# A change to a kernel

A Trainium2 kernel in Tile for eight cores. Each change is traced through the code before it is run; then its result is given, and at the end why.

## The inputs

From the reference program:

~~~python
kernel_name = 'mk_flamingo_gated_d1_seqx_r2_72094f'
~~~

The reference program's inputs, by name, type and shape, before any split over the cores:

~~~text
x: bfloat16 [8, 512, 512]
ctx_1024: bfloat16 [8, 120, 512]
g_xattn: bfloat16 [1]
g_ffn: bfloat16 [1]
L0_xattn_Wq: bfloat16 [512, 512]
L0_xattn_bq: bfloat16 [512]
L0_xattn_Wk: bfloat16 [512, 512]
L0_xattn_bk: bfloat16 [512]
L0_xattn_Wv: bfloat16 [512, 512]
L0_xattn_bv: bfloat16 [512]
L0_xattn_We: bfloat16 [8, 512, 512]
L0_xattn_be: bfloat16 [8, 512]
L0_xattn_Wo: bfloat16 [512, 512]
L0_xattn_bo: bfloat16 [512]
L0_ffn_w_gate: bfloat16 [512, 8]
L0_ffn_w_expert: bfloat16 [512, 512]
L0_ffn_b_expert: bfloat16 [512]
~~~

## The kernel

This version passes the check below.

~~~python
import concourse.bass as bass
import concourse.tile as tile
from concourse import mybir
from concourse import libnrt
from concourse.libnrt import PhysicalAddress
ALU = mybir.AluOpType
AF = mybir.ActivationFunctionType
AX = mybir.AxisListType
BF = mybir.dt.bfloat16
F32 = mybir.dt.float32
ALL = ("core_a", "core_b", "hbm")
D = 512
NK = 120
H = 16
CAP = 100
EPS = 1e-5
SCALE = 1.0 / (32.0 ** 0.5)
def input_shard_spec():
    return {
        "x": (ALL, None, None),
        "ctx_1024": (ALL, None, None),
        "L0_xattn_We": (None, None, ALL),
    }
def _target(arm, rank):
    lg = arm.logical - arm.logical % 8 + rank
    return PhysicalAddress.from_phys(libnrt.logical_to_physical_core_id(lg, arm.node_id_4))
def _engines(arm, dst):
    fab = libnrt.fabric_of("TRN2")
    return fab.get_dma_mask(arm.pa.rid, int(arm.pa.se_id), dst.rid, int(dst.se_id))
def _split_engines(arm):
    left = list(range(16))
    reach = {}
    for r in range(8):
        m = _engines(arm, _target(arm, r))
        reach[r] = [e for e in range(16) if m >> e & 1]
    masks = {}
    for r in sorted(range(8), key=lambda r: len(reach[r])):
        mine = [e for e in left if e in reach[r]][:2]
        assert len(mine) == 2
        for e in mine:
            left.remove(e)
        masks[r] = (1 << mine[0]) | (1 << mine[1])
    return masks
def _arrivals(arm, rank):
    src = _target(arm, rank)
    m = libnrt.fabric_of("TRN2").get_dma_mask(src.rid, int(src.se_id), arm.pa.rid, int(arm.pa.se_id))
    return bin(m).count("1")
def kernel(tc: tile.TileContext, ins: dict, outs: list) -> None:
    nc = tc.nc
    out = outs[0]
    out_v = out.rearrange("b (j p) d -> p b j d", p=128)
    ET = mybir.EngineType
    PE, ACT, DVE, POOL, SP = nc.tensor, nc.scalar, nc.vector, nc.gpsimd, nc.sync
    GROUPS = [list(range(8))]
    GW = D + 9
    NS = 2 + 3 + 7
    with (
        tc.sbuf_pool(name="const", bufs=1) as cp,
        tc.sbuf_pool(name="rot", bufs=2) as rp,
        tc.psum_pool(name="psE", bufs=4) as psE,
        tc.psum_pool(name="psS", bufs=2) as psS,
        tc.psum_pool(name="psM", bufs=2) as psM,
        tc.manual_schedule(engines={ET.PE, ET.Activation, ET.DVE, ET.Pool, ET.SP}),
    ):
        WG = cp.tile([128, 4, GW], BF, name="WG")
        cnt_all = cp.tile([32, 32], BF, name="cnt_all")
        gath = cp.tile([128, 8, 4, D], BF, name="gath")
        gfin = cp.tile([128, 8, 4, D], BF, name="gfin")
        cc_cm = tc.collective(replica_groups=GROUPS, shared_outs=[WG[:], cnt_all[:], gath[:], gfin[:]], sems=NS)
        cc = cc_cm.__enter__()
        s_wg, s_cnt = cc.sems[0:2]
        s_x1 = cc.sems[2:5]
        s_fin = [None] + list(cc.sems[5:12])
        def T(shape, dt, name):
            return cp.tile(shape, dt, name=name)
        xs = T([128, 4, D], BF, "xs")
        xv = ins["x"].rearrange("b (j p) d -> p (b j) d", p=128)
        def load_w(name, eng):
            t = T([128, 4, D], BF, "sb_" + name)
            eng.dma_start(out=t[:], in_=ins[name].rearrange("(c p) d -> p c d", p=128))
            return t
        SP.dma_start(out=xs[:, 0:2, :], in_=xv[:, 0:2, :])
        SP.dma_start(out=xs[:, 2:4, :], in_=xv[:, 2:4, :])
        Wq = load_w("L0_xattn_Wq", SP)
        Wes = T([128, 8, 4, 64], BF, "Wes")
        SP.dma_start(out=Wes[:], in_=ins["L0_xattn_We"].rearrange("e (p q) d -> p e q d", q=4))
        Wo = load_w("L0_xattn_Wo", SP)
        ctx = T([NK, D], BF, "ctx")
        SP.dma_start(out=ctx[:], in_=ins["ctx_1024"].rearrange("b k d -> (b k) d"))
        Wk = load_w("L0_xattn_Wk", SP)
        Wv = load_w("L0_xattn_Wv", SP)
        bv_bc = T([NK, D], BF, "bv_bc")
        SP.dma_start(out=bv_bc[:], in_=ins["L0_xattn_bv"][:].unsqueeze(0).to_broadcast([NK, D]))
        Wx = load_w("L0_ffn_w_expert", SP)
        gg = T([128, 2], BF, "gg")
        ACT.dma_start(out=gg[:, 0:1], in_=ins["g_xattn"][:].unsqueeze(0).to_broadcast([128, 1]))
        ACT.dma_start(out=gg[:, 1:2], in_=ins["g_ffn"][:].unsqueeze(0).to_broadcast([128, 1]))
        be = T([8, D], BF, "be")
        ACT.dma_start(out=be[:], in_=ins["L0_xattn_be"][:, :])
        bqk = T([12, 128], BF, "bqk")
        ACT.dma_start(out=bqk[0:4, :], in_=ins["L0_xattn_bo"].rearrange("(c p) -> c p", p=128))
        ACT.dma_start(out=bqk[4:8, :], in_=ins["L0_xattn_bq"].rearrange("(c p) -> c p", p=128))
        ACT.dma_start(out=bqk[8:12, :], in_=ins["L0_xattn_bk"].rearrange("(c p) -> c p", p=128))
        ones = T([128, 128], BF, "ones")
        wz = T([128, D], BF, "wz")
        DVE.memset(ones[:], 1.0)
        DVE.memset(wz[:], 0.0)
        ident = T([128, 128], BF, "ident")
        POOL.affine_select(out=ident[:], in_=ones[:], pattern=[[-1, 128]], compare_op=ALU.is_equal,
                           fill=0.0, base=0, channel_multiplier=1)
        Wg9 = T([128, 4, 9], BF, "Wg9")
        POOL.memset(Wg9[:], 1.0 / 512)
        POOL.dma_start(out=Wg9[:, :, 0:8], in_=ins["L0_ffn_w_gate"].rearrange("(c p) e -> p c e", p=128))
        bo_row = T([1, D], BF, "bo_row")
        POOL.dma_start(out=bo_row[:], in_=ins["L0_xattn_bo"][:].unsqueeze(0))
        nhalf = T([128, 4], F32, "nhalf")
        phalf = T([128, 4], F32, "phalf")
        POOL.memset(nhalf[:], -0.5)
        POOL.memset(phalf[:], 0.5)
        nsel = T([128, 4, 128], BF, "nsel")
        nsel0 = T([128, 4, 4], BF, "nsel0")
        neg16 = T([128, 4, 4], BF, "neg16")
        DVE.memset(neg16[:], -1.0)
        POOL.affine_select(out=nsel0[:], in_=neg16[:], pattern=[[-32, 4], [-1, 4]], compare_op=ALU.is_equal,
                           fill=0.0, base=0, channel_multiplier=1)
        nsel1 = T([128, 4], F32, "nsel1")
        KT = T([128, 4, 128], BF, "KT")
        DVE.memset(KT[:], 0.0)
        V = T([NK, H, 33], BF, "V")
        DVE.memset(V[:], 1.0)
        negone = T([128, 128], BF, "negone")
        DVE.memset(negone[:], -1.0)
        L32 = T([128, 32], BF, "L32")
        DVE.memset(L32[:], 0.0)
        DVE.memset(L32[:, 0:1], -1.0)
        eight = T([1, 128], BF, "eight")
        DVE.memset(eight[:], 8.0)
        def keep_warm(n, pool=psM, tag="M"):
            warm = pool.tile([128, D], F32, name="warm", tag=tag)
            for _ in range(n):
                PE.matmul(warm[:], lhsT=ones[:], rhs=wz[:], start=True, stop=True)
        keep_warm(9)
        tg = T([128, 2], F32, "tg")
        ACT.activation(out=tg[:], in_=gg[:], func=AF.Tanh)
        tg8 = T([128, 1], F32, "tg8")
        ACT.mul(tg8[:], tg[:, 0:1], 0.125)
        def transposes(dst, src, evacs, strided=False):
            for half in range(2):
                ps = psE.tile([128, 2, D], BF, name="tp", tag="E")
                for k in range(2):
                    c = half * 2 + k
                    for o in range(4):
                        s = src[:, o, c::4] if strided else src[:, o, c * 128:(c + 1) * 128]
                        PE.transpose(ps[:, k, o * 128:(o + 1) * 128], s, ident[:])
                if evacs[half] is ACT:
                    ACT.copy(dst[:, half * 2:half * 2 + 2, :], ps[:])
                else:
                    evacs[half].tensor_copy(dst[:, half * 2:half * 2 + 2, :], ps[:])
        st1 = T([128, 4, 6], F32, "st1")
        mv1 = T([128, 4, 2], F32, "mv1")
        rs1 = T([128, 4], F32, "rs1")
        xn = T([128, 4, D], BF, "xn")
        for j in range(4):
            DVE.bn_stats(out=st1[:, j, :], in_=xs[:, j, :])
        for j in range(4):
            DVE.bn_aggr(out=mv1[:, j, :], in_=st1[:, j, :])
        DVE.tensor_scalar(out=rs1[:], in0=mv1[:, :, 1], scalar1=EPS, scalar2=None, op0=ALU.add)
        DVE.tensor_reduce(out=nsel1[:].unsqueeze(2), in_=nsel0[:].rearrange("p i c -> p c i"), axis=AX.X, op=ALU.add)
        POOL.tensor_tensor(out=rs1[:], in0=rs1[:], in1=nhalf[:], op=ALU.pow)
        nmx = T([128, 4, 128], BF, "nmx")
        POOL.memset(nmx[:], 0.0)
        POOL.tensor_copy(nsel[:], nsel1[:].unsqueeze(2).to_broadcast([128, 4, 128]))
        Sx = T([128, 4, 128], BF, "Sx")
        POOL.memset(Sx[:], 0.0)
        wgt8 = T([128, 8], F32, "wgt8")
        for e in range(8):
            POOL.memset(wgt8[:, e:e + 1], float(8 - e))
        bemb = T([128, 4, 128], BF, "bemb")
        cvTb = T([128, 4, 128], BF, "cvTb")
        WqT = T([128, 4, D], BF, "WqT")
        transposes(WqT, Wq, [ACT, ACT])
        wem = psS.tile([128, 4, 65], F32, name="wem", tag="S")
        for e in range(8):
            PE.matmul(wem[:, :, 0:64], lhsT=ident[:], rhs=Wes[:, e], start=(e == 0), stop=(e == 7))
        for q in range(4):
            PE.matmul(wem[:, q, 64:65], lhsT=be[:, q::4], rhs=ones[0:8, 0:1], start=True, stop=True)
        Wem = T([128, 4, 65], BF, "Wem")
        for j in range(4):
            DVE.tensor_scalar(out=xn[:, j, :], in0=xs[:, j, :], scalar1=mv1[:, j, 0:1], scalar2=rs1[:, j:j + 1],
                              op0=ALU.subtract, op1=ALU.mult)
        ACT.copy(Wem[:], wem[:])
        bT = psS.tile([128, 12], BF, name="bT", tag="S")
        PE.transpose(bT[:], bqk[:], ident[0:12, 0:12])
        xnT = T([128, 4, D], BF, "xnT")
        transposes(xnT, xn, [ACT, DVE])
        bT_s = T([128, 12], F32, "bT_s")
        DVE.tensor_copy(bT_s[:], bT[:])
        WoT = T([128, 4, D], BF, "WoT")
        transposes(WoT, Wo, [ACT, DVE], strided=True)
        bo_t = T([128, 4], F32, "bo_t")
        DVE.tensor_scalar(out=bo_t[:], in0=bT_s[:, 0:4], scalar1=tg[:, 0:1], scalar2=None, op0=ALU.mult)
        QT = T([128, 4, D], BF, "QT")
        def q_proj(c):
            ps = psM.tile([128, D], F32, name="q_ps", tag="M")
            for dc in range(4):
                PE.matmul(ps[:], lhsT=WqT[:, dc, c * 128:(c + 1) * 128], rhs=xnT[:, dc, :], start=(dc == 0), stop=(dc == 3))
            ACT.activation(out=QT[:, c, :], in_=ps[:], func=AF.Identity, bias=bT_s[:, 4 + c:5 + c], scale=1.0)
        q_proj(0)
        ctxT = T([128, 4, NK], BF, "ctxT")
        cps = psS.tile([128, 4, NK], BF, name="cps", tag="S")
        for c in range(4):
            PE.transpose(cps[:, c, :], ctx[:, c * 128:(c + 1) * 128], ident[0:NK, 0:NK])
        DVE.tensor_copy(ctxT[:], cps[:])
        q_proj(1)
        WkT = T([128, 4, D], BF, "WkT")
        transposes(WkT, Wk, [DVE, DVE])
        q_proj(2)
        k_ps = psS.tile([128, 4, NK], F32, name="k_ps", tag="S")
        for c in range(4):
            for dc in range(4):
                PE.matmul(k_ps[:, c, :], lhsT=WkT[:, dc, c * 128:(c + 1) * 128], rhs=ctxT[:, dc, :],
                          start=(dc == 0), stop=(dc == 3))
        DVE.tensor_tensor(out=KT[:, :, 0:NK], in0=k_ps[:], in1=bT_s[:, 8:12].unsqueeze(2).to_broadcast([128, 4, NK]), op=ALU.add)
        q_proj(3)
        WvT = T([128, 4, D], BF, "WvT")
        transposes(WvT, Wv, [DVE, ACT])
        nmT = T([128, 4, 128], BF, "nmT")
        JS = [slice(j * 128, (j + 1) * 128) for j in range(4)]
        ST, PT, OP, ON, OTs, X1T, YP = {}, {}, {}, {}, {}, {}, {}
        def scores(j, part, pool, tag):
            ss = {i: pool.tile([128, 4, NK], F32, name="s_ps", tag=tag) for i in part}
            for c in range(4):
                for i in part:
                    PE.matmul(ss[i][:, c, :], lhsT=QT[32 * i:32 * i + 32, c, JS[j]], rhs=KT[32 * i:32 * i + 32, c, 0:NK],
                              start=True, stop=True)
            for i in part:
                DVE.tensor_reduce(out=nmx[:, j, 32 * i:32 * i + 4].unsqueeze(2), in_=ss[i][:], axis=AX.X, op=ALU.max)
        def maxT(j):
            ps = psS.tile([128, 128], BF, name="m_ps", tag="S")
            PE.transpose(ps[:], nmx[:, j, :], ident[:])
            ACT.copy(nmT[:, j, :], ps[:])
        def scoresT_a(j):
            st = [psE.tile([128, 4, 128], F32, name="st_ps", tag="E") for _ in range(4)]
            for c in range(4):
                for i in range(4):
                    PE.matmul(st[i][:, c, :], lhsT=KT[32 * i:32 * i + 32, c, :], rhs=QT[32 * i:32 * i + 32, c, JS[j]],
                              start=(c == 0), stop=False)
            maxT(j)
            ST[j] = st
            PT[j] = rp.tile([NK, 4, 4, 128], BF, name="PT")
        def scoresT_b(j):
            for c in range(4):
                for i in range(4):
                    PE.matmul(ST[j][i][:, c, :], lhsT=nsel[32 * i:32 * i + 4, c, :], rhs=nmT[32 * i:32 * i + 4, j, :],
                              start=False, stop=(c == 3))
        def exps(j, i):
            ACT.activation(out=PT[j][:, i], in_=ST[j][i][0:NK], func=AF.Exp, scale=SCALE)
        def attn_out(j):
            on = rp.tile([128, 4, 4, 32], BF, name="On")
            for hh in range(2):
                ps = psM.tile([128, 8, 33], F32, name="o_ps", tag="M")
                for k in range(8):
                    c, i = hh * 2 + k // 4, k % 4
                    PE.matmul(ps[:, k, :], lhsT=PT[j][:, i, c, :], rhs=V[:, 4 * c + i, :], start=True, stop=True)
                rec = rp.tile([128, 8, 1], F32, name="rec")
                DVE.reciprocal(rec[:], ps[:, :, 32:33])
                DVE.tensor_tensor(out=on[:, hh * 2:hh * 2 + 2].rearrange("p c i d -> p (c i) d"), in0=ps[:, :, 0:32],
                                  in1=rec[:].to_broadcast([128, 8, 32]), op=ALU.mult)
            ON[j] = on
        def attn_outT(j):
            ps = psM.tile([128, 4, 128], BF, name="ot_ps", tag="M")
            for c in range(4):
                PE.transpose(ps[:, c, :], ON[j][:, c].rearrange("p i d -> p (i d)"), ident[:])
            ot = rp.tile([128, 4, 128], BF, name="OT")
            ACT.copy(ot[:], ps[:])
            OTs[j] = ot
        x1 = T([128, 4, D], BF, "x1")
        lgr = T([128, 4, 9], F32, "lgr")
        ssq = T([128, 4], F32, "ssq")
        msq = T([128, 4], F32, "msq")
        rs2 = T([128, 4], F32, "rs2")
        ve2 = T([128, 4], F32, "ve2")
        def logits(j):
            ps = psS.tile([128, 9], F32, name="gl_ps", tag="S")
            for c in range(4):
                PE.matmul(ps[:], lhsT=xT[:, c, JS[j]], rhs=Wg9[:, c, :], start=(c == 0), stop=False)
            for c in range(4):
                PE.matmul(ps[:], lhsT=OTs[j][:, c, :], rhs=WG[:, c, D:GW], start=False, stop=(c == 3))
            DVE.tensor_tensor(out=lgr[:, j, :], in0=ps[:], in1=gcs[:, 1, :], op=ALU.add)
            POOL.tensor_copy(Sx[:, j, 0::32], lgr[:, j, 8:9].to_broadcast([128, 4]))
        def x1_mm(j):
            ps = psM.tile([128, D], F32, name="x1_ps", tag="M")
            for c in range(4):
                PE.matmul(ps[:], lhsT=OTs[j][:, c, :], rhs=WG[:, c, 0:D], start=(c == 0), stop=(c == 3))
            return ps
        def x1_add(j, ps):
            DVE.tensor_add(x1[:, j, :], ps[:], xb[:, j, :])
        def x1_sq(j):
            junk = rp.tile([128, D], BF, name="junk")
            ACT.activation(out=junk[:], in_=x1[:, j, :], func=AF.Square, accum_out=ssq[:, j:j + 1])
        def x1_var(j):
            js = slice(j, j + 1)
            POOL.tensor_tensor(out=msq[:, js], in0=lgr[:, j, 8:9], in1=lgr[:, j, 8:9], op=ALU.mult)
            POOL.tensor_scalar(out=ve2[:, js], in0=ssq[:, js], scalar1=1.0 / D, scalar2=EPS, op0=ALU.mult, op1=ALU.add)
            POOL.tensor_tensor(out=ve2[:, js], in0=ve2[:, js], in1=msq[:, js], op=ALU.subtract)
            POOL.tensor_tensor(out=rs2[:, js], in0=ve2[:, js], in1=nhalf[:, 0:1], op=ALU.pow)
            POOL.tensor_tensor(out=Sx[:, j, 1:2], in0=ve2[:, js], in1=phalf[:, 0:1], op=ALU.pow)
        def x1T_mm(j):
            ps = psM.tile([128, 4, 128], BF, name="xt_ps", tag="M")
            t = rp.tile([128, 5, 128], BF, name="x1T")
            for c in range(4):
                PE.transpose(ps[:, c, :], x1[:, j, c * 128:(c + 1) * 128], ident[:])
            X1T[j] = t
            DVE.tensor_copy(t[:, 0:4, :], ps[:])
        def sxT_mm(j, eng):
            ps = psS.tile([128, 128], BF, name="sx_ps", tag="S")
            PE.transpose(ps[:], Sx[:, j, :], ident[:])
            if eng is ACT:
                ACT.copy(X1T[j][:, 4, :], ps[:])
            else:
                DVE.tensor_copy(X1T[j][:, 4, :], ps[:])
        ysb = T([128, 2, D], F32, "ysb")
        lg = T([128, 4, 8], F32, "lg")
        mx = T([128, 4], F32, "mx")
        eq = T([128, 4, 8], F32, "eq")
        mi = T([128, 4], F32, "mi")
        M = T([128, 4, 8], BF, "M")
        def route_first():
            b = [128, 3, 8]
            w8 = wgt8[:].unsqueeze(1).to_broadcast(b)
            DVE.tensor_tensor(out=lg[:, 0:3], in0=lgr[:, 0:3, 8:9].to_broadcast(b),
                              in1=gcs[:, 0, 0:8].unsqueeze(1).to_broadcast(b), op=ALU.mult)
            DVE.tensor_tensor(out=lg[:, 0:3], in0=lg[:, 0:3], in1=lgr[:, 0:3, 0:8], op=ALU.add)
            DVE.tensor_reduce(out=mx[:, 0:3].unsqueeze(2), in_=lg[:, 0:3], axis=AX.X, op=ALU.max)
            DVE.tensor_tensor(out=lg[:, 0:3], in0=lg[:, 0:3], in1=mx[:, 0:3].unsqueeze(2).to_broadcast(b), op=ALU.subtract)
            DVE.scalar_tensor_tensor(out=eq[:, 0:3], in0=lg[:, 0:3], scalar=0.0, in1=w8, op0=ALU.is_equal, op1=ALU.mult)
            DVE.tensor_reduce(out=mi[:, 0:3].unsqueeze(2), in_=eq[:, 0:3], axis=AX.X, op=ALU.max)
            DVE.tensor_tensor(out=M[:, 0:3], in0=mi[:, 0:3].unsqueeze(2).to_broadcast(b), in1=w8, op=ALU.is_equal)
        def route(j):
            js = slice(j, j + 1)
            DVE.scalar_tensor_tensor(out=lg[:, j, :], in0=gcs[:, 0, 0:8], scalar=lgr[:, j, 8:9], in1=lgr[:, j, 0:8],
                                     op0=ALU.mult, op1=ALU.add)
            DVE.tensor_reduce(out=mx[:, js], in_=lg[:, j, :], axis=AX.X, op=ALU.max)
            DVE.scalar_tensor_tensor(out=eq[:, j, :], in0=lg[:, j, :], scalar=mx[:, js], in1=wgt8[:], op0=ALU.is_equal, op1=ALU.mult)
            DVE.tensor_reduce(out=mi[:, js], in_=eq[:, j, :], axis=AX.X, op=ALU.max)
            DVE.tensor_scalar(out=M[:, j, :], in0=wgt8[:], scalar1=mi[:, js], scalar2=None, op0=ALU.is_equal)
        def y_mm(j, chunks):
            if j not in YP:
                YP[j] = psE.tile([128, D], F32, name="y_ps", tag="E")[:]
            for c in chunks:
                rhs = Wx[:, c, :] if c < 4 else R[:]
                PE.matmul(YP[j], lhsT=X1T[j][:, c, :], rhs=rhs, start=(c == 0), stop=(c == 4))
        def y_evac(j):
            ACT.copy(ysb[:, j, :], YP[j])
            YP[j] = ysb[:, j, :]
        scores(0, (0, 1), psS, "S")
        scores(0, (2, 3), psM, "M")
        G = T([64, GW], BF, "G")
        g_ps = psE.tile([64, D], F32, name="g_ps", tag="E")
        for q in range(4):
            PE.matmul(g_ps[:], lhsT=Wem[:, q, 0:64], rhs=WoT[:, q, :], start=(q == 0), stop=(q == 3))
        wc_ps = psE.tile([128, 4, 65], F32, name="wc_ps", tag="E")
        for oc in range(4):
            for q in range(4):
                PE.matmul(wc_ps[:, oc, :], lhsT=WoT[:, q, oc * 128:(oc + 1) * 128], rhs=Wem[:, q, :],
                          start=(q == 0), stop=(q == 3))
        ACT.activation(out=G[:, 0:D], in_=g_ps[:], func=AF.Copy, scale=tg8[0:64])
        WcB = T([128, 4, 64], BF, "WcN")
        ACT.activation(out=WcB[:], in_=wc_ps[:, :, 0:64], func=AF.Copy, scale=tg8[:])
        cvt0 = T([128, 4], F32, "cvt0")
        ACT.activation(out=cvt0[:], in_=wc_ps[:, :, 64], func=AF.Copy, scale=tg8[:])
        cvT = T([128, 4], F32, "cvT")
        POOL.tensor_tensor(out=cvT[:], in0=cvt0[:], in1=bo_t[:], op=ALU.add)
        POOL.tensor_copy(cvTb[:], cvT[:].unsqueeze(2).to_broadcast([128, 4, 128]))
        POOL.tensor_copy(bemb[:], Wem[:, :, 64:65].to_broadcast([128, 4, 128]))
        v_ps = psE.tile([NK, D], F32, name="v_ps", tag="E")
        for dc in range(4):
            PE.matmul(v_ps[:], lhsT=ctxT[:, dc, :], rhs=WvT[:, dc, :], start=(dc == 0), stop=(dc == 3))
        Vf = T([NK, D], F32, "Vf")
        ACT.copy(Vf[:], v_ps[:])
        POOL.tensor_tensor(out=V[:, :, 0:32], in0=Vf[:].rearrange("p (h d) -> p h d", d=32),
                           in1=bv_bc[:].rearrange("p (h d) -> p h d", d=32), op=ALU.add)
        g2 = psE.tile([64, 9], F32, name="g2", tag="E")
        for oc in range(4):
            PE.matmul(g2[:], lhsT=WcB[:, oc, :], rhs=Wg9[:, oc, :], start=(oc == 0), stop=(oc == 3))
        ACT.copy(G[:, D:GW], g2[:])
        for arm in tc.SwitchCoreId([ET.Pool], n=128):
            me = arm.logical % 8
            masks = _split_engines(arm)
            dst = WG[(me % 2) * 64:(me % 2) * 64 + 64, me // 2, :]
            transfers = []
            for r in range(8):
                pa = _target(arm, r)
                transfers.append(bass.RemoteDMATransfer(
                    dma_engine_mask=masks[r], srcs=[G[:]],
                    dsts=[bass.Dst(dst, rid=pa.rid, pnc=pa.pnc, write_sem=s_wg.sem)],
                ))
            cc.remote_dma_fused(transfers)
        cc.wait_inc(s_wg, 16, acquire=[WG[:]])
        scores(1, (0, 1), psS, "S")
        scoresT_a(0)
        cvb = psM.tile([128, D], F32, name="cvb_ps", tag="M")
        for q in range(4):
            PE.matmul(cvb[:], lhsT=bemb[:, q, :], rhs=WoT[:, q, :], start=(q == 0), stop=False)
        PE.matmul(cvb[:], lhsT=eight[:], rhs=bo_row[:], start=False, stop=True)
        scoresT_b(0)
        exps(0, 0)
        exps(0, 1)
        scores(1, (2, 3), psS, "S")
        cv_bc = T([128, D], F32, "cv_bc")
        DVE.tensor_scalar(out=cv_bc[:], in0=cvb[:], scalar1=tg8[:], scalar2=None, op0=ALU.mult)
        xb = T([128, 4, D], F32, "xb")
        for j in range(4):
            POOL.tensor_add(xb[:, j, :], xs[:, j, :], cv_bc[:])
        r_ps = psM.tile([128, D], F32, name="r_ps", tag="M")
        for oc in range(4):
            PE.matmul(r_ps[32 * oc:32 * oc + 32, :], lhsT=L32[:], rhs=Wx[:, oc, :], start=True, stop=True)
        R = T([128, D], BF, "R")
        DVE.tensor_copy(R[:], r_ps[:])
        SP.dma_start(out=R[1:2, :], in_=ins["L0_ffn_b_expert"][:].unsqueeze(0))
        gc = psM.tile([128, 2, 9], F32, name="gc_ps", tag="M")
        for oc in range(4):
            PE.matmul(gc[:, 0, :], lhsT=negone[:], rhs=Wg9[:, oc, :], start=(oc == 0), stop=(oc == 3))
        for oc in range(4):
            PE.matmul(gc[:, 1, :], lhsT=cvTb[:, oc, :], rhs=Wg9[:, oc, :], start=(oc == 0), stop=(oc == 3))
        gcs = T([128, 2, 9], F32, "gcs")
        DVE.tensor_copy(gcs[:], gc[:])
        exps(0, 2)
        exps(0, 3)
        xT = T([128, 4, D], BF, "xT")
        def x_transposes(half):
            ps = psM.tile([128, 2, D], BF, name="tp", tag="M")
            for k in range(2):
                c = half * 2 + k
                for o in range(4):
                    PE.transpose(ps[:, k, o * 128:(o + 1) * 128], xs[:, o, c * 128:(c + 1) * 128], ident[:])
            DVE.tensor_copy(xT[:, half * 2:half * 2 + 2, :], ps[:])
        x_transposes(0)
        x_transposes(1)
        def send_x1(h):
            hs = (slice(0, 2), slice(2, 3), slice(3, 4))[h]
            for arm in tc.SwitchCoreId([ET.Pool, ET.SP], n=128):
                me = arm.logical % 8
                if me:
                    pa = _target(arm, 0)
                    cc.remote_dma(gath[:, me, hs, :], x1[:, hs, :], remote_sem=s_x1[h], pid=pa.pnc, routing_id=pa.rid,
                                  dma_engine_mask=_engines(arm, pa))
                else:
                    cc.wait_inc(s_x1[h], sum(_arrivals(arm, r) for r in range(1, 8)), acquire=[gath[:, :, hs, :]])
                    for j in range(hs.start, hs.stop):
                        SP.dma_start(out=out_v[:, 1:8, j], in_=gath[:, 1:8, j, :])
        for k in range(4):
            last = k == 3
            if not last:
                scoresT_a(k + 1)
                if k:
                    x1T_mm(k - 1)
                scoresT_b(k + 1)
                exps(k + 1, 0)
                attn_out(k)
            else:
                attn_out(k)
                x1T_mm(k - 1)
                route_first()
            if k + 2 < 4:
                scores(k + 2, (0, 1), psS, "S")
            if not last:
                exps(k + 1, 1)
            if k:
                x1_sq(k - 1)
                x1_var(k - 1)
                y_mm(k - 1, (0, 1))
            attn_outT(k)
            if not last:
                exps(k + 1, 2)
            if k:
                y_mm(k - 1, (2, 3))
            if k + 2 < 4:
                scores(k + 2, (2, 3), psS, "S")
            if not last:
                exps(k + 1, 3)
            if last:
                logits(k)
                route(k)
            xp = x1_mm(k)
            if k:
                sxT_mm(k - 1, DVE)
                y_mm(k - 1, (4,))
            if k in (1, 2):
                y_evac(k - 1)
            x1_add(k, xp)
            if not last:
                logits(k)
            if k == 0:
                tri = T([128, 128], BF, "tri")
                POOL.affine_select(out=tri[:], in_=ones[:], pattern=[[1, 128]], compare_op=ALU.is_ge,
                                   fill=0.0, base=0, channel_multiplier=-1)
                rm_all = T([32, 32], BF, "rm_all")
                POOL.affine_select(out=rm_all[:], in_=ones[0:32, 0:32], pattern=[[1, 32]], compare_op=ALU.is_gt,
                                   fill=0.0, base=0, channel_multiplier=-1)
                pid = POOL.partition_id()
                rmask = T([32, 4, 128], BF, "rmask")
                POOL.tensor_copy(rmask[:], rm_all[:, bass.ds(pid * 4, 4)].unsqueeze(2).to_broadcast([32, 4, 128]))
                sel4 = T([128, 4, 4], BF, "sel4")
                POOL.memset(sel4[:], 0.0)
                for j in range(4):
                    POOL.memset(sel4[:, j, j:j + 1], 1.0)
                cnt = T([4, 32], BF, "cnt")
                POOL.memset(cnt[:], 0.0)
                rgrp = T([32, 8], BF, "rgrp")
                rgr1 = T([32, 8], BF, "rgr1")
                POOL.affine_select(out=rgr1[:], in_=ones[0:32, 0:8], pattern=[[-4, 8]], compare_op=ALU.is_ge,
                                   fill=0.0, base=0, channel_multiplier=1)
                POOL.affine_select(out=rgrp[:], in_=rgr1[:], pattern=[[4, 8]], compare_op=ALU.is_ge,
                                   fill=0.0, base=3, channel_multiplier=-1)
            if k == 1:
                send_x1(0)
            if k == 2:
                send_x1(1)
        cnp = psS.tile([4, 8], F32, name="cnt_ps", tag="S")
        for j in range(4):
            PE.matmul(cnp[:], lhsT=sel4[:, j, :], rhs=M[:, j, :], start=(j == 0), stop=(j == 3))
        DVE.tensor_copy(cnt[:, 0:8], cnp[:])
        inc = cc.remote_dma_broadcast_einops(cnt_all[:], cnt[:], remote_sem=s_cnt, repeat="R p f -> S (R p) f")
        cc.wait_inc(s_cnt, inc, acquire=[cnt_all[:]])
        loc = psS.tile([128, 4, 8], F32, name="loc_ps", tag="S")
        PE.matmul(loc[:].rearrange("p a b -> p (a b)"), lhsT=tri[:], rhs=M[:].rearrange("p a b -> p (a b)"), start=True, stop=False)
        x1_sq(3)
        x1_var(3)
        x1T_mm(3)
        ex = T([128, 4, 8], F32, "ex")
        se = T([128, 4], F32, "se")
        gs = T([128, 4], F32, "gs")
        Mg = T([128, 4, 8], F32, "Mg")
        DVE.tensor_scalar(out=lg[:, 3, :], in0=lg[:, 3, :], scalar1=mx[:, 3:4], scalar2=None, op0=ALU.subtract)
        for j in range(4):
            ACT.activation(out=ex[:, j, :], in_=lg[:, j, :], func=AF.Exp, scale=rs2[:, j:j + 1], accum_out=se[:, j:j + 1])
        DVE.reciprocal(gs[:], se[:])
        DVE.scalar_tensor_tensor(out=gs[:], in0=gs[:], scalar=tg[:, 1:2], in1=rs2[:], op0=ALU.mult, op1=ALU.mult)
        DVE.tensor_tensor(out=Mg[:], in0=M[:], in1=gs[:].unsqueeze(2).to_broadcast([128, 4, 8]), op=ALU.mult)
        y_mm(3, (0, 1, 2, 3))
        sxT_mm(3, ACT)
        send_x1(2)
        for j in range(4):
            PE.matmul(loc[:, j, :], lhsT=rmask[:, j, :], rhs=cnt_all[:, 0:8], start=False, stop=(j == 3))
        prev = psS.tile([32, 8], F32, name="prev_ps", tag="S")
        PE.matmul(prev[:], lhsT=rm_all[:], rhs=cnt_all[:, 0:8], start=True, stop=True)
        y_mm(3, (4,))
        kp = T([128, 4, 8], F32, "kp")
        DVE.scalar_tensor_tensor(out=kp[:], in0=loc[:], scalar=float(CAP), in1=Mg[:], op0=ALU.is_le, op1=ALU.mult)
        room = T([32, 8], F32, "room")
        DVE.scalar_tensor_tensor(out=room[:], in0=prev[:], scalar=float(CAP), in1=cnt_all[:, 0:8], op0=ALU.is_lt, op1=ALU.mult)
        kk = T([128, 4], F32, "kk")
        DVE.tensor_reduce(out=kk[:].unsqueeze(2), in_=kp[:], axis=AX.X, op=ALU.add)
        rany = T([32, 1], BF, "rany")
        with nc.allow_low_precision("only zero or not matters"):
            DVE.tensor_reduce(out=rany[:], in_=room[:], axis=AX.X, op=ALU.max)
        fps = psS.tile([1, 8], F32, name="flag_ps", tag="S")
        PE.matmul(fps[:], lhsT=rany[:], rhs=rgrp[:], start=True, stop=True)
        fin = T([128, 4, D], BF, "fin")
        def final(eng, j):
            eng.scalar_tensor_tensor(out=fin[:, j, :], in0=YP[j], scalar=kk[:, j:j + 1], in1=x1[:, j, :],
                                     op0=ALU.mult, op1=ALU.add)
        ft = T([128, 2, D], BF, "ft")
        for j in range(2):
            ACT.activation(out=ft[:, j, :], in_=YP[j], func=AF.Copy, scale=kk[:, j:j + 1])
        POOL.tensor_tensor(out=fin[:, 0, :], in0=ft[:, 0, :], in1=x1[:, 0, :], op=ALU.add)
        final(DVE, 2)
        flags = T([1, 8], mybir.dt.int32, "flags")
        DVE.tensor_scalar(out=flags[:], in0=fps[:], scalar1=0.5, scalar2=None, op0=ALU.is_gt)
        final(DVE, 3)
        DVE.tensor_tensor(out=fin[:, 1, :], in0=ft[:, 1, :], in1=x1[:, 1, :], op=ALU.add)
        for arm in tc.SwitchCoreId([ET.Pool, ET.SP], n=128):
            me = arm.logical % 8
            if me:
                pa = _target(arm, 0)
                flag = nc.values_load(flags[0:1, me:me + 1], engines=[ET.Pool], min_val=0, max_val=1)
                with tc.If(flag > 0):
                    for js in (slice(2, 3), slice(3, 4), slice(0, 2)):
                        cc.remote_dma(gfin[:, me, js, :], fin[:, js, :], remote_sem=s_fin[me], pid=pa.pnc,
                                      routing_id=pa.rid, dma_engine_mask=_engines(arm, pa))
            else:
                SP.dma_start(out=out_v[:, 0], in_=fin[:])
                for r in range(1, 8):
                    flag = nc.values_load(flags[0:1, r:r + 1], engines=[ET.SP, ET.Pool], min_val=0, max_val=1)
                    with tc.If(flag > 0):
                        cc.wait_inc(s_fin[r], 3 * _arrivals(arm, r), acquire=[gfin[:, r, :, :]])
                        SP.dma_start(out=out_v[:, r], in_=gfin[:, r, :, :])
        cc_cm.__exit__(None, None, None)
~~~

## The check

Each version is built for the chip and then run in the instruction-level simulator with its race detector on. The run must end, and the outputs must be finite and agree with the reference within bounds. A version can fail by a data race, a semaphore race, a deadlock, NaN or inf, wrong values, a read of memory that it has not written, or a refusal by the build. The simulator fills memory that was never written with NaN and refuses most reads of bytes that still belong to an earlier tile. Tile gives a tile its slot at its first write; tiles of one tag take their slots in the order in which the code first writes them, while other ready work may be reordered; a deadlock over slots is found when the kernel is built. The race detector takes semaphore waits and drains, with what follows from them, as order. Queue order serves between TensorE's matmuls and transposes, except in the row-tile case below; on another engine it does not order a compute instruction's write after an earlier compute instruction's read, whatever the distance. It also counts as data races, when nothing orders them, two engines on one PSUM bank and 32-partition quadrant, reads included; two matmuls from different row tiles of one tiling mode into one bank and quadrant; and two Pool instructions in which different Q7 cores both read or both write the same 16 partitions, the cores being counted from each operand's start partition. A wait on an engine's compute instruction covers its earlier compute instructions. Most reads of SBUF or PSUM bytes last written under another tensor's name are refused, padding included.

## Change 1, to the kernel above

~~~diff
--- before.py
+++ after.py
@@ -53,7 +53,7 @@
     PE, ACT, DVE, POOL, SP = nc.tensor, nc.scalar, nc.vector, nc.gpsimd, nc.sync
     GROUPS = [list(range(8))]
     GW = D + 9
-    NS = 2 + 3 + 7
+    NS = 2 + 4 + 7
     with (
         tc.sbuf_pool(name="const", bufs=1) as cp,
         tc.sbuf_pool(name="rot", bufs=2) as rp,
@@ -69,8 +69,8 @@
         cc_cm = tc.collective(replica_groups=GROUPS, shared_outs=[WG[:], cnt_all[:], gath[:], gfin[:]], sems=NS)
         cc = cc_cm.__enter__()
         s_wg, s_cnt = cc.sems[0:2]
-        s_x1 = cc.sems[2:5]
-        s_fin = [None] + list(cc.sems[5:12])
+        s_x1 = cc.sems[2:6]
+        s_fin = [None] + list(cc.sems[6:13])
         def T(shape, dt, name):
             return cp.tile(shape, dt, name=name)
         xs = T([128, 4, D], BF, "xs")
@@ -139,11 +139,9 @@
             warm = pool.tile([128, D], F32, name="warm", tag=tag)
             for _ in range(n):
                 PE.matmul(warm[:], lhsT=ones[:], rhs=wz[:], start=True, stop=True)
-        keep_warm(9)
-        tg = T([128, 2], F32, "tg")
-        ACT.activation(out=tg[:], in_=gg[:], func=AF.Tanh)
-        tg8 = T([128, 1], F32, "tg8")
-        ACT.mul(tg8[:], tg[:, 0:1], 0.125)
+        keep_warm(5)
+        xT = T([128, 4, D], BF, "xT")
+        WqT = T([128, 4, D], BF, "WqT")
         def transposes(dst, src, evacs, strided=False):
             for half in range(2):
                 ps = psE.tile([128, 2, D], BF, name="tp", tag="E")
@@ -156,6 +154,11 @@
                     ACT.copy(dst[:, half * 2:half * 2 + 2, :], ps[:])
                 else:
                     evacs[half].tensor_copy(dst[:, half * 2:half * 2 + 2, :], ps[:])
+        transposes(xT, xs, [ACT, ACT])
+        tg = T([128, 2], F32, "tg")
+        ACT.activation(out=tg[:], in_=gg[:], func=AF.Tanh)
+        tg8 = T([128, 1], F32, "tg8")
+        ACT.mul(tg8[:], tg[:, 0:1], 0.125)
         st1 = T([128, 4, 6], F32, "st1")
         mv1 = T([128, 4, 2], F32, "mv1")
         rs1 = T([128, 4], F32, "rs1")
@@ -177,8 +180,7 @@
             POOL.memset(wgt8[:, e:e + 1], float(8 - e))
         bemb = T([128, 4, 128], BF, "bemb")
         cvTb = T([128, 4, 128], BF, "cvTb")
-        WqT = T([128, 4, D], BF, "WqT")
-        transposes(WqT, Wq, [ACT, ACT])
+        transposes(WqT, Wq, [ACT, DVE])
         wem = psS.tile([128, 4, 65], F32, name="wem", tag="S")
         for e in range(8):
             PE.matmul(wem[:, :, 0:64], lhsT=ident[:], rhs=Wes[:, e], start=(e == 0), stop=(e == 7))
@@ -189,6 +191,7 @@
             DVE.tensor_scalar(out=xn[:, j, :], in0=xs[:, j, :], scalar1=mv1[:, j, 0:1], scalar2=rs1[:, j:j + 1],
                               op0=ALU.subtract, op1=ALU.mult)
         ACT.copy(Wem[:], wem[:])
+        POOL.tensor_copy(bemb[:], Wem[:, :, 64:65].to_broadcast([128, 4, 128]))
         bT = psS.tile([128, 12], BF, name="bT", tag="S")
         PE.transpose(bT[:], bqk[:], ident[0:12, 0:12])
         xnT = T([128, 4, D], BF, "xnT")
@@ -221,6 +224,12 @@
                 PE.matmul(k_ps[:, c, :], lhsT=WkT[:, dc, c * 128:(c + 1) * 128], rhs=ctxT[:, dc, :],
                           start=(dc == 0), stop=(dc == 3))
         DVE.tensor_tensor(out=KT[:, :, 0:NK], in0=k_ps[:], in1=bT_s[:, 8:12].unsqueeze(2).to_broadcast([128, 4, NK]), op=ALU.add)
+        r_ps = psM.tile([128, D], F32, name="r_ps", tag="M")
+        for oc in range(4):
+            PE.matmul(r_ps[32 * oc:32 * oc + 32, :], lhsT=L32[:], rhs=Wx[:, oc, :], start=True, stop=True)
+        R = T([128, D], BF, "R")
+        ACT.copy(R[:], r_ps[:])
+        SP.dma_start(out=R[1:2, :], in_=ins["L0_ffn_b_expert"][:].unsqueeze(0))
         q_proj(3)
         WvT = T([128, 4, D], BF, "WvT")
         transposes(WvT, Wv, [DVE, ACT])
@@ -245,7 +254,6 @@
                 for i in range(4):
                     PE.matmul(st[i][:, c, :], lhsT=KT[32 * i:32 * i + 32, c, :], rhs=QT[32 * i:32 * i + 32, c, JS[j]],
                               start=(c == 0), stop=False)
-            maxT(j)
             ST[j] = st
             PT[j] = rp.tile([NK, 4, 4, 128], BF, name="PT")
         def scoresT_b(j):
@@ -255,23 +263,26 @@
                               start=False, stop=(c == 3))
         def exps(j, i):
             ACT.activation(out=PT[j][:, i], in_=ST[j][i][0:NK], func=AF.Exp, scale=SCALE)
-        def attn_out(j):
-            on = rp.tile([128, 4, 4, 32], BF, name="On")
-            for hh in range(2):
-                ps = psM.tile([128, 8, 33], F32, name="o_ps", tag="M")
-                for k in range(8):
-                    c, i = hh * 2 + k // 4, k % 4
-                    PE.matmul(ps[:, k, :], lhsT=PT[j][:, i, c, :], rhs=V[:, 4 * c + i, :], start=True, stop=True)
-                rec = rp.tile([128, 8, 1], F32, name="rec")
-                DVE.reciprocal(rec[:], ps[:, :, 32:33])
-                DVE.tensor_tensor(out=on[:, hh * 2:hh * 2 + 2].rearrange("p c i d -> p (c i) d"), in0=ps[:, :, 0:32],
-                                  in1=rec[:].to_broadcast([128, 8, 32]), op=ALU.mult)
-            ON[j] = on
+        def attn_out_half(j, hh):
+            if hh == 0:
+                ON[j] = rp.tile([128, 4, 4, 32], BF, name="On")
+                OP[j] = [None, None]
+            ps = psM.tile([128, 8, 33], F32, name="o_ps", tag="M")
+            OP[j][hh] = ps
+            for k in range(8):
+                c, i = hh * 2 + k // 4, k % 4
+                PE.matmul(ps[:, k, :], lhsT=PT[j][:, i, c, :], rhs=V[:, 4 * c + i, :], start=True, stop=True)
+        def norm(j, hh):
+            ps = OP[j][hh]
+            rec = rp.tile([128, 8, 1], F32, name="rec")
+            DVE.reciprocal(rec[:], ps[:, :, 32:33])
+            DVE.tensor_tensor(out=ON[j][:, hh * 2:hh * 2 + 2].rearrange("p c i d -> p (c i) d"), in0=ps[:, :, 0:32],
+                              in1=rec[:].to_broadcast([128, 8, 32]), op=ALU.mult)
         def attn_outT(j):
             ps = psM.tile([128, 4, 128], BF, name="ot_ps", tag="M")
             for c in range(4):
                 PE.transpose(ps[:, c, :], ON[j][:, c].rearrange("p i d -> p (i d)"), ident[:])
-            ot = rp.tile([128, 4, 128], BF, name="OT")
+            ot = T([128, 4, 128], BF, "OT%d" % j)
             ACT.copy(ot[:], ps[:])
             OTs[j] = ot
         x1 = T([128, 4, D], BF, "x1")
@@ -307,7 +318,7 @@
             POOL.tensor_tensor(out=Sx[:, j, 1:2], in0=ve2[:, js], in1=phalf[:, 0:1], op=ALU.pow)
         def x1T_mm(j):
             ps = psM.tile([128, 4, 128], BF, name="xt_ps", tag="M")
-            t = rp.tile([128, 5, 128], BF, name="x1T")
+            t = T([128, 5, 128], BF, "x1T%d" % j)
             for c in range(4):
                 PE.transpose(ps[:, c, :], x1[:, j, c * 128:(c + 1) * 128], ident[:])
             X1T[j] = t
@@ -372,7 +383,6 @@
         cvT = T([128, 4], F32, "cvT")
         POOL.tensor_tensor(out=cvT[:], in0=cvt0[:], in1=bo_t[:], op=ALU.add)
         POOL.tensor_copy(cvTb[:], cvT[:].unsqueeze(2).to_broadcast([128, 4, 128]))
-        POOL.tensor_copy(bemb[:], Wem[:, :, 64:65].to_broadcast([128, 4, 128]))
         v_ps = psE.tile([NK, D], F32, name="v_ps", tag="E")
         for dc in range(4):
             PE.matmul(v_ps[:], lhsT=ctxT[:, dc, :], rhs=WvT[:, dc, :], start=(dc == 0), stop=(dc == 3))
@@ -380,7 +390,8 @@
         ACT.copy(Vf[:], v_ps[:])
         POOL.tensor_tensor(out=V[:, :, 0:32], in0=Vf[:].rearrange("p (h d) -> p h d", d=32),
                            in1=bv_bc[:].rearrange("p (h d) -> p h d", d=32), op=ALU.add)
-        g2 = psE.tile([64, 9], F32, name="g2", tag="E")
+        maxT(0)
+        g2 = psM.tile([64, 9], F32, name="g2", tag="M")
         for oc in range(4):
             PE.matmul(g2[:], lhsT=WcB[:, oc, :], rhs=Wg9[:, oc, :], start=(oc == 0), stop=(oc == 3))
         ACT.copy(G[:, D:GW], g2[:])
@@ -399,46 +410,31 @@
         cc.wait_inc(s_wg, 16, acquire=[WG[:]])
         scores(1, (0, 1), psS, "S")
         scoresT_a(0)
+        scoresT_b(0)
+        exps(0, 0)
+        exps(0, 1)
         cvb = psM.tile([128, D], F32, name="cvb_ps", tag="M")
         for q in range(4):
             PE.matmul(cvb[:], lhsT=bemb[:, q, :], rhs=WoT[:, q, :], start=(q == 0), stop=False)
         PE.matmul(cvb[:], lhsT=eight[:], rhs=bo_row[:], start=False, stop=True)
-        scoresT_b(0)
-        exps(0, 0)
-        exps(0, 1)
         scores(1, (2, 3), psS, "S")
+        exps(0, 2)
+        exps(0, 3)
         cv_bc = T([128, D], F32, "cv_bc")
-        DVE.tensor_scalar(out=cv_bc[:], in0=cvb[:], scalar1=tg8[:], scalar2=None, op0=ALU.mult)
+        ACT.activation(out=cv_bc[:], in_=cvb[:], func=AF.Copy, scale=tg8[:])
         xb = T([128, 4, D], F32, "xb")
         for j in range(4):
             POOL.tensor_add(xb[:, j, :], xs[:, j, :], cv_bc[:])
-        r_ps = psM.tile([128, D], F32, name="r_ps", tag="M")
-        for oc in range(4):
-            PE.matmul(r_ps[32 * oc:32 * oc + 32, :], lhsT=L32[:], rhs=Wx[:, oc, :], start=True, stop=True)
-        R = T([128, D], BF, "R")
-        DVE.tensor_copy(R[:], r_ps[:])
-        SP.dma_start(out=R[1:2, :], in_=ins["L0_ffn_b_expert"][:].unsqueeze(0))
         gc = psM.tile([128, 2, 9], F32, name="gc_ps", tag="M")
         for oc in range(4):
             PE.matmul(gc[:, 0, :], lhsT=negone[:], rhs=Wg9[:, oc, :], start=(oc == 0), stop=(oc == 3))
         for oc in range(4):
             PE.matmul(gc[:, 1, :], lhsT=cvTb[:, oc, :], rhs=Wg9[:, oc, :], start=(oc == 0), stop=(oc == 3))
         gcs = T([128, 2, 9], F32, "gcs")
-        DVE.tensor_copy(gcs[:], gc[:])
-        exps(0, 2)
-        exps(0, 3)
-        xT = T([128, 4, D], BF, "xT")
-        def x_transposes(half):
-            ps = psM.tile([128, 2, D], BF, name="tp", tag="M")
-            for k in range(2):
-                c = half * 2 + k
-                for o in range(4):
-                    PE.transpose(ps[:, k, o * 128:(o + 1) * 128], xs[:, o, c * 128:(c + 1) * 128], ident[:])
-            DVE.tensor_copy(xT[:, half * 2:half * 2 + 2, :], ps[:])
-        x_transposes(0)
-        x_transposes(1)
+        ACT.copy(gcs[:], gc[:])
+        keep_warm(3)
         def send_x1(h):
-            hs = (slice(0, 2), slice(2, 3), slice(3, 4))[h]
+            hs = slice(h, h + 1)
             for arm in tc.SwitchCoreId([ET.Pool, ET.SP], n=128):
                 me = arm.logical % 8
                 if me:
@@ -453,43 +449,51 @@
             last = k == 3
             if not last:
                 scoresT_a(k + 1)
-                if k:
-                    x1T_mm(k - 1)
+                maxT(k + 1)
+            attn_out_half(k, 0)
+            attn_out_half(k, 1)
+            if not last:
                 scoresT_b(k + 1)
-                exps(k + 1, 0)
-                attn_out(k)
-            else:
-                attn_out(k)
-                x1T_mm(k - 1)
-                route_first()
-            if k + 2 < 4:
-                scores(k + 2, (0, 1), psS, "S")
-            if not last:
-                exps(k + 1, 1)
             if k:
                 x1_sq(k - 1)
                 x1_var(k - 1)
-                y_mm(k - 1, (0, 1))
+            if not last:
+                exps(k + 1, 0)
+                exps(k + 1, 1)
+            norm(k, 0)
+            if k >= 2:
+                x1T_mm(k - 2)
+            norm(k, 1)
+            if k + 2 < 4:
+                scores(k + 2, (0, 1), psS, "S")
+            if k >= 2:
+                y_mm(k - 2, (0, 1))
+            else:
+                keep_warm(2, psE, "E")
             attn_outT(k)
             if not last:
                 exps(k + 1, 2)
-            if k:
-                y_mm(k - 1, (2, 3))
+                exps(k + 1, 3)
+            if last:
+                route_first()
+            if k >= 2:
+                y_mm(k - 2, (2, 3))
+            else:
+                keep_warm(2, psE, "E")
             if k + 2 < 4:
                 scores(k + 2, (2, 3), psS, "S")
-            if not last:
-                exps(k + 1, 3)
+            if k >= 2:
+                sxT_mm(k - 2, DVE)
+                y_mm(k - 2, (4,))
+                y_evac(k - 2)
             if last:
                 logits(k)
                 route(k)
-            xp = x1_mm(k)
-            if k:
-                sxT_mm(k - 1, DVE)
-                y_mm(k - 1, (4,))
-            if k in (1, 2):
-                y_evac(k - 1)
-            x1_add(k, xp)
-            if not last:
+            elif k:
+                x1_add(k - 1, x1_mm(k - 1))
+                logits(k)
+            else:
+                keep_warm(3)
                 logits(k)
             if k == 0:
                 tri = T([128, 128], BF, "tri")
@@ -520,14 +524,22 @@
         cnp = psS.tile([4, 8], F32, name="cnt_ps", tag="S")
         for j in range(4):
             PE.matmul(cnp[:], lhsT=sel4[:, j, :], rhs=M[:, j, :], start=(j == 0), stop=(j == 3))
-        DVE.tensor_copy(cnt[:, 0:8], cnp[:])
+        ACT.copy(cnt[:, 0:8], cnp[:])
         inc = cc.remote_dma_broadcast_einops(cnt_all[:], cnt[:], remote_sem=s_cnt, repeat="R p f -> S (R p) f")
         cc.wait_inc(s_cnt, inc, acquire=[cnt_all[:]])
         loc = psS.tile([128, 4, 8], F32, name="loc_ps", tag="S")
         PE.matmul(loc[:].rearrange("p a b -> p (a b)"), lhsT=tri[:], rhs=M[:].rearrange("p a b -> p (a b)"), start=True, stop=False)
+        x1_add(2, x1_mm(2))
+        x1_sq(2)
+        x1_var(2)
+        x1_add(3, x1_mm(3))
+        x1T_mm(2)
         x1_sq(3)
         x1_var(3)
+        y_mm(2, (0, 1, 2, 3))
         x1T_mm(3)
+        sxT_mm(2, ACT)
+        y_mm(2, (4,))
         ex = T([128, 4, 8], F32, "ex")
         se = T([128, 4], F32, "se")
         gs = T([128, 4], F32, "gs")
@@ -541,6 +553,7 @@
         y_mm(3, (0, 1, 2, 3))
         sxT_mm(3, ACT)
         send_x1(2)
+        send_x1(3)
         for j in range(4):
             PE.matmul(loc[:, j, :], lhsT=rmask[:, j, :], rhs=cnt_all[:, 0:8], start=False, stop=(j == 3))
         prev = psS.tile([32, 8], F32, name="prev_ps", tag="S")
~~~

### Trace

1. Hunks in order.
   - `NS` 12→13; `s_x1 = cc.sems[2:6]`; `s_fin` from `sems[6:13]`.
   - `keep_warm(5)`; `xT` and `WqT` are allocated early, and `transposes(xT, xs, [ACT, ACT])` goes through psE. The tanh follows it.
   - `transposes(WqT, Wq, [ACT, DVE])`; the `bemb` copy moves up behind `ACT.copy(Wem...)`.
   - `r_ps`/`R` move before `q_proj(3)`, evacuated by ACT, tag M.
   - `maxT` leaves `scoresT_a`; `attn_out` splits into `attn_out_half` and `norm`; `OT%d` and `x1T%d` become const tiles.
   - `g2` goes to psM; `maxT(0)` stands before it.
   - `scoresT_b(0)` and the exps are reordered round `cvb`; `cv_bc`, `gcs` and `cnt` are evacuated by ACT; `x_transposes` is removed.
   - `send_x1(h)` covers one j.
   - The main loop is re-pipelined: `x1T_mm`, `y_mm`, `sxT_mm` and `y_evac` lag by two, `x1_add` lags by one.
   - The tail gains `x1_add(2)`, `x1_sq(2)`, `x1_var(2)`, `x1_add(3)`, the y work for j=2 and `send_x1(3)`.

2. Semaphores. 2+4+7 = 13. `sems[2:6]` gives four and `sems[6:13]` gives seven; with the leading None, `s_fin[1..7]` exist. `send_x1` is called with h = 0 (k=1), 1 (k=2), 2 and 3 in the tail. `hs = slice(h, h + 1)` keeps `range(hs.start, hs.stop)` at one trip. Each `s_x1[h]` is waited for once, at the sum of arrivals. The indices agree.

3. Early xT. The source is `xs`, loaded by the first two SP DMAs; `ident` is made by Pool before. The `tp` tile is 2·512·2 = 2048 bytes, one bank. ACT evacuates both halves before its tanh, and neither waits on the tanh. `logits` reads `xT` under that same name. The layout `src[:, o, c*128:(c+1)*128]` equals that of the removed `x_transposes`. This closes.

4. WqT's second half on DVE. The copy stands after the `rs1` add and `nsel1`, before the `xn` operations. It waits only for PE transposes, which wait for `Wq` and `ident`. No loop arises. The `bemb` copy on Pool reads `Wem`, written by the ACT line directly above, and `rs1`'s pow is already ahead of it on Pool; no later producer of `Wem` stands behind it.

5. R. Four matmuls write partitions 32·oc of one bank with a full 128-row stationary operand, so they are different column tiles, which the Trainium skill's PSUM page allows on disjoint partitions. `ACT.copy(R[:], r_ps[:])` precedes the DMA to `R[1:2]`, a tracked write after write. ACT may read PSUM. The M order q_proj(2), r_ps, q_proj(3) has an evacuation for each tile.

6. Slots before the loop. S: scores(0) takes two, `maxT(0)` follows their reduces; the other two score tiles are in M and their reduces are ahead on DVE, so `nmx[:,0,:]` is complete. M: two score tiles, `g2`, `cvb`, `gc`, each evacuated by an instruction that follows its matmuls, and warm, which nothing reads. E: `g_ps`, `wc_ps`, `v_ps`, then four `st_ps`. No slot is asked for before its releaser can run.

7. The loop, k=0, with PE in order: scoresT_a(1), maxT(1), two o_ps in M, scoresT_b(1). ACT: `exps(1,0)`, `exps(1,1)`. DVE: norm(0,0), norm(0,1). The first `keep_warm(2, psE, "E")` needs the slot of `exps(1,0)`, ready; the second can take `exps(1,1)`'s. `maxT(1)` reads `nmx[:,1,:]` from scores(1), done. The last branch at k=0 is `else: keep_warm(3); logits(k)`. `x1_mm` is not called in this trip, so nothing writes `x1`.

8. k=1. Question: is `x1[:,0,:]` written before its first reader? The trip runs scoresT_a(2), maxT(2), the two halves, scoresT_b(2), then the retained context lines:
   `if k: x1_sq(k - 1); x1_var(k - 1)`.
   With k=1 this is `ACT.activation(out=junk[:], in_=x1[:, 0, :], func=AF.Square, accum_out=ssq[:, 0:1])`. The only writer of `x1` is `DVE.tensor_add(x1[:, j, :], ps[:], xb[:, j, :])` in `x1_add`. For j=0 it is called from `elif k: x1_add(k - 1, x1_mm(k - 1))`, at the end of this same trip. The read stands before the write in program order. Dependency tracking takes that pair as write after read, so it does not hold the Square back; it holds the add back behind it. The whole tile `x1` has no write at all before this instruction, so it has not even received its slot.

9. Further trips. k=2: `x1_sq(1)` reads `x1[:,1,:]`, while `x1_add(1)` stands at the end of k=2. k=3: `x1_sq(2)` precedes the tail's `x1_add(2)`. In the tail `x1_sq(2)` and `x1_var(2)` appear again, this time correctly after the add, which shows that the loop lines kept an offset of one too few after `x1_add` moved. For j=0 and j=1 no second Square repairs `ssq`, so `rs2[:,0]`, `Sx[:,0,1]` and then the softmax scale would come from never-written bytes too.

10. Remaining places. `x1T_mm(0)` at k=2 reads `x1[:,0,:]`, written at the end of k=1. `x1T%d` and `OT%d` are each made once per j, and the growth is 2 KiB + 2.5 KiB, small. `y_evac` is called with j = 0, 1 only, fitting `ysb`. y_mm(0) at k=2 takes E after `exps(3,0)`, which is ahead on ACT. `send_x1(0)` at k=1 and `send_x1(1)` at k=2 follow their adds.

11. Weighing. Semaphores, slots and moved evacuations close. The Square of `x1[:,0,:]` at k=1 comes on every schedule before any write to `x1`, because the only writer follows it in the code and dependency tracking holds that add back behind it. The forecast is a read of memory never written, met at `x1_sq(0)`. NaN in `ssq` would be the form if only the fill were noticed, but the unwritten tile is met first.

Verdict before the run: it reads memory that it has not written, or goes out of bounds (chance of passing: 3 in 100).

### Result

The version read memory that it had not written, or went out of bounds.

~~~text
concourse.bass_interp.WorkerFailure: Worker process crashed during simulation: 1 (exit code 1), 2 (exit code 1), 3 (exit code 1), 4 (exit code 1), 5 (exit code 1), 6 (exit code 1), 7 (exit code 1), 8 (exit code 1)
Worker 1 raised RuntimeError: Attempt to read data for sbuf tensor x1_430 (id: 62) accessed memory that's uninitialized
(The other workers' errors are in this exception's `raised`, and on stderr.)
~~~

## Trying a fix

Step 8 found it: the never-written `x1_430` of the message, cited by worker 1, is the tile `x1`, read by `x1_sq(0)` at k=1 before `x1_add(0)`. Step 9 names the same slip for j=1 and j=2. The loop lines need a lag of two, which mends all three.

~~~diff
--- before.py
+++ after.py
@@ -455,7 +455,7 @@
             if not last:
                 scoresT_b(k + 1)
-            if k:
-                x1_sq(k - 1)
-                x1_var(k - 1)
+            if k >= 2:
+                x1_sq(k - 2)
+                x1_var(k - 2)
             if not last:
                 exps(k + 1, 0)
~~~

The Squares of j=0 and j=1 now run at k=2 and k=3, one trip after their adds and ahead of `sxT_mm(k - 2, DVE)`; j=2 and j=3 keep their tail calls. `lgr` is written by then. No tile or slot is added. ACT waits only for an add already issued on DVE, so no cycle appears. The remaining risk is a second fault in the reordered slots or the tail that the early stop hid. Chance of passing: 87 in 100.

The patched version passed the check.

The pass confirms that the early Squares were the fault and that the tail they hid holds in the simulator; the patched version was not run on a chip. The patch cures: each Square and its `x1_var` now follow the add. No move of the change is given up. Placing both calls behind `x1_add(k - 1, x1_mm(k - 1))` would put each Square after its add too; that variant was not run.

## Why change 1 failed

The rule comes from the check's text: a version can fail by a read of memory that it has not written, and here the Square's read was refused. Here the only add for the slice stands later in the code than its Square, so it cannot serve that Square.

In the earlier passing kernel `x1_add(k, xp)` ran within trip k, and the loop squared that j one trip later, so the offset of one was safe there.

A chip would be harmed (not run): leftover bytes would reach `ssq`, then `rs2`, `Sx` and the softmax scale, with no later Square for j=0 or 1.

The trace in hindsight. The forecast was right. Step 8 decided it, and step 9 extended it correctly to j=1 and j=2; the patched version has none of these early reads. Its passing check also went through the unchanged moves closed in steps 2 to 7 and 10, the semaphore slices, slot order and moved evacuations, in the build and the simulator only.

To carry over. When a loop is re-pipelined and a producer moves to a later trip, list each consumer's trip and index for the first trips, unchanged context lines included. A consumer that now stands ahead of its write in the code reads before it, and dependency tracking keeps that order. A consumer that still stands behind the moved write is safe at its old offset.
